# A change to a kernel

A Trainium2 kernel in Tile for eight cores. Each change is traced through the code before it is run; then its result is given, and at the end why.

## The inputs

From the reference program:

~~~python
kernel_name = 'mk_xattn_ffn_d1_seqx_r4_c909bc'
~~~

The reference program's inputs, by name, type and shape, before any split over the cores:

~~~text
x: bfloat16 [8, 256, 512]
ctx_2048: bfloat16 [8, 256, 512]
L0_xattn_Wq: bfloat16 [256, 256]
L0_xattn_bq: bfloat16 [256]
L0_xattn_Wk: bfloat16 [256, 256]
L0_xattn_bk: bfloat16 [256]
L0_xattn_Wv: bfloat16 [256, 256]
L0_xattn_bv: bfloat16 [256]
L0_xattn_Wo: bfloat16 [256, 256]
L0_xattn_bo: bfloat16 [256]
L0_ffn_rms_weight: bfloat16 [512]
L0_ffn_router_w: bfloat16 [512, 8]
L0_ffn_w_gate: bfloat16 [8, 512, 256]
L0_ffn_w_up: bfloat16 [8, 512, 256]
L0_ffn_w_down: bfloat16 [8, 256, 512]
L0_ffn_sw_gate: bfloat16 [512, 256]
L0_ffn_sw_up: bfloat16 [512, 256]
L0_ffn_sw_down: bfloat16 [256, 512]
~~~

## The kernel

This version passes the check below.

~~~python
import contextlib
import concourse.bass as bass
from concourse import mybir
from concourse.masks import make_identity
from concourse.replica_groups import get_hbm_peer
F32 = mybir.dt.float32
BF = mybir.dt.bfloat16
ACT = mybir.ActivationFunctionType
ALU = mybir.AluOpType
PAIR = ("core_a", "core_b")
C, T, E, F = 256, 512, 8, 256
EN = mybir.EngineType
ORDERED = {EN.PE, EN.Activation, EN.DVE, EN.SP, EN.Pool}
SHIFT = 64.0
CHANNEL = 35.75
QMAX, KSUM = 7.0, 80.0
RC_MAX = 1e29
CAP = 64
GROUPS = [list(range(8))]
def input_shard_spec():
    spec = {"x": (PAIR, None, None), "ctx_2048": (PAIR, None, None)}
    for n in ("Wq", "Wk", "Wv", "Wo"):
        spec["L0_xattn_" + n] = ("hbm", None)
    for n in ("bq", "bk", "bv", "bo"):
        spec["L0_xattn_" + n] = ("hbm",)
    return spec
def kernel(tc, ins, outs):
    nc = tc.nc
    out = outs[0]
    with tc.sbuf_pool(name="sb", bufs=1) as sb, tc.psum_pool(name="ps", bufs=1) as ps, tc.manual_schedule(engines=ORDERED):
        tiles = {}
        def sbt(shape, dt, name):
            if name not in tiles:
                tiles[name] = sb.tile(shape, dt, name=name)
            return tiles[name]
        def bank(name, tag="mm", dt=F32, shape=(128, T)):
            return ps.tile(list(shape), dt, name=name, tag=tag, bufs={"s": 3, "av": 1, "mm": 1}[tag])
        stack = contextlib.ExitStack()
        x_sb = [sbt([128, 2, T], BF, f"x_sb{b}") for b in range(2)]
        c_sb = [sbt([128, 2, T], BF, f"c_sb{b}") for b in range(2)]
        xo = sbt([128, 2, T], BF, "xo")
        wn = {k: sbt([128, C], BF, "wn_" + k) for k in "qkvo"}
        brow = sbt([2, C], BF, "brow")
        brow2 = sbt([2, T], BF, "brow2")
        warm = sbt([128, T], BF, "warm")
        nc.vector.memset(warm[:], 0.0)
        nc.vector.memset(brow[:], 0.0)
        ones = sbt([128, 1], BF, "ones")
        nc.gpsimd.memset(ones[:], 1.0)
        nc.vector.memset(brow2[:], 0.0)
        by_head = sbt([128, 128], BF, "by_head")
        nc.vector.memset(by_head[:], 0.0)
        for h in range(4):
            nc.vector.memset(by_head[32 * h : 32 * h + 32, 32 * h : 32 * h + 32], 1.0)
        pm = sbt([128, 2, 2], F32, "pm")
        for j, v in enumerate((1.0 / CHANNEL, -1.0 / CHANNEL, 1e-20, -1e-20)):
            nc.vector.memset(pm[:, j // 2, j % 2 : j % 2 + 1], v)
        def rows(ap):
            return ap.rearrange("(a p) t -> p a t", p=128)
        def load_w(eng, k):
            return eng.dma_start(out=wn[k][:], in_=ins["L0_xattn_W" + k][:, :])
        def row1(n):
            return ins[n][:].rearrange("(o c) -> o c", o=1)
        def behind(d, prior):
            tc.add_manual_dep(d.ins, prior.ins.name, mybir.DependencyInfo(mybir.DependencyClass.Sync, mybir.DependencyReason.DATA), reason="bulk loads behind urgent ones")
        for ct in range(2):
            nc.sync.dma_start(out=x_sb[0][:, ct], in_=ins["x"][0, ct * 128 : ct * 128 + 128, :])
        load_w(nc.sync, "k")
        nc.sync.dma_start(out=c_sb[0][:], in_=rows(ins["ctx_2048"][0]))
        load_w(nc.sync, "q")
        load_w(nc.sync, "v")
        ident = sbt([128, 128], BF, "ident")
        for j, n in enumerate(("L0_xattn_bq", "L0_xattn_bk")):
            nc.gpsimd.dma_start(
                out=brow[j : j + 1, 0:C].rearrange("o (h k) -> o h k", k=32)[:, :, 0:16],
                in_=ins[n][:].rearrange("(o h k) -> o h k", o=1, k=16),
            )
        make_identity(nc, ident[:])
        mhalf = sbt([128, 2], F32, "mhalf")
        nc.gpsimd.memset(mhalf[:], -0.5)
        nc.sync.dma_start(out=x_sb[1][:], in_=rows(ins["x"][1]))
        nc.sync.dma_start(out=c_sb[1][:], in_=rows(ins["ctx_2048"][1]))
        load_w(nc.sync, "o")
        rw = sbt([128, 4, E], BF, "rw")
        wg = sbt([128, 9, 4, F], BF, "wg")
        wu = sbt([128, 9, 4, F], BF, "wu")
        wd = sbt([128, 9, 2, T], BF, "wd")
        nc.sync.dma_start(out=wg[:, 8], in_=rows(ins["L0_ffn_sw_gate"][:, :]))
        nc.sync.dma_start(out=wu[:, 8], in_=rows(ins["L0_ffn_sw_up"][:, :]))
        member = nc.sync.partition_id() % 2
        for b in range(2):
            nc.sync.dma_start(out=xo[:, b], in_=ins["x"][b, bass.ds(member * 128, 128), :])
        nc.sync.dma_start(out=rw[:], in_=rows(ins["L0_ffn_router_w"][:, :]))
        for e0 in range(0, 8, 2):
            for n, t in (("L0_ffn_w_gate", wg), ("L0_ffn_w_up", wu)):
                nc.sync.dma_start(out=t[:, e0 : e0 + 2], in_=ins[n][e0 : e0 + 2].rearrange("e (a p) f -> p e a f", p=128))
        def load_down(prior):
            behind(nc.sync.dma_start(out=wd[:, 8], in_=rows(ins["L0_ffn_sw_down"][:, :])), prior)
            for e0 in range(0, 8, 2):
                nc.sync.dma_start(out=wd[:, e0 : e0 + 2], in_=ins["L0_ffn_w_down"][e0 : e0 + 2].rearrange("e (a p) f -> p e a f", p=128))
        bqk = sbt([128, 2, 2], F32, "bqk")
        bvo = sbt([128, 2], F32, "bvo")
        rmsw = sbt([128, 4], F32, "rmsw")
        v_sb = [sbt([128, 4, 8, 17], BF, f"v_sb{b}") for b in range(2)]
        upto = sbt([128, 128], BF, "upto")
        slots = sbt([128, E, CAP], BF, "slots")
        wcomb = [sbt([128, 128], BF, f"wcomb{b}") for b in range(2)]
        sel = sbt([128, 8, 128], BF, "sel")
        wqT = sbt([128, 2, 2, 4, 32], BF, "wqT")
        wkT = sbt([128, 2, 2, 4, 32], BF, "wkT")
        wvT = sbt([128, 2, 128], BF, "wvT")
        woT = sbt([128, 2, 128], BF, "woT")
        nc.vector.memset(wkT[:, :, :, :, 16:32], 0.0)
        nc.vector.memset(wqT[:, :, :, :, 16:32], 0.0)
        def transpose_w(name, dst, padded, eng, tag):
            pt = bank("wt_ps", tag, BF, (128, 2, 128))
            for ct in range(2):
                nc.tensor.transpose(pt[:, ct], wn[name][:, ct * 128 : ct * 128 + 128], ident[:])
            if padded:
                o = dst[:, :, :, :, 0:16].rearrange("p a g h k -> p a (g h) k")
                i = pt[:].rearrange("p a (gh k) -> p a gh k", k=16)
            else:
                o, i = dst[:], pt[:]
            if eng == "act":
                nc.scalar.copy(out=o, in_=i)
            else:
                nc.vector.tensor_copy(out=o, in_=i)
        xn = x_sb
        ln = {}
        def ln1_stats(b, cts=(0, 1)):
            st = sbt([128, 2, 6], F32, f"st1_{b}")
            mv = sbt([128, 2, 2], F32, f"mv1_{b}")
            ve = sbt([128, 2], F32, f"ve1_{b}")
            r = sbt([128, 2], F32, f"r1_{b}")
            for ct in cts:
                nc.vector.bn_stats(out=st[:, ct], in_=x_sb[b][:, ct])
                nc.vector.bn_aggr(out=mv[:, ct], in_=st[:, ct])
                nc.gpsimd.tensor_scalar(out=ve[:, ct : ct + 1], in0=mv[:, ct, 1:2], scalar1=1e-5, scalar2=None, op0=ALU.add)
                nc.gpsimd.tensor_tensor(out=r[:, ct : ct + 1], in0=ve[:, ct : ct + 1], in1=mhalf[:, 0:1], op=ALU.pow)
            ln[b] = mv, r
        def ln1_apply(b):
            mv, r = ln[b]
            for ct in range(2):
                nc.vector.tensor_scalar(out=xn[b][:, ct], in0=x_sb[b][:, ct], scalar1=mv[:, ct, 0:1], scalar2=r[:, ct : ct + 1], op0=ALU.subtract, op1=ALU.mult)
        qT = [sbt([128, 2, T], BF, f"qT{b}") for b in range(2)]
        kT = [sbt([128, 2, T], BF, f"kT{b}") for b in range(2)]
        pq = {}
        def proj_qk(b, g, j, eng, tag, pre=0):
            src, w = ((xn, wqT), (c_sb, wkT))[j]
            p = pq[b, g, j] = bank("qk_ps", tag)
            for _ in range(pre):
                nc.tensor.matmul(p[:], lhsT=warm[:, 0:128], rhs=warm[:], start=True, stop=True)
            for ct in range(2):
                nc.tensor.matmul(p[:], lhsT=w[:, ct, g].rearrange("p h k -> p (h k)"), rhs=src[b][:, ct], start=ct == 0, stop=ct == 1)
            if eng:
                evac_qk(b, g, j, eng)
        def first_qk(j):
            src, w = ((xn, wqT), (c_sb, wkT))[j]
            p = pq["first", j] = [bank("qk2_ps", tg) for tg in (("s", "s"), ("s", "mm"))[j]]
            for ct in range(2):
                for hf in ((1, 0), (0, 1))[j]:
                    nc.tensor.matmul(p[hf][:, 0:C], lhsT=w[:, ct, 0].rearrange("p h k -> p (h k)"), rhs=src[0][:, ct, hf * C : hf * C + C], start=ct == 0, stop=ct == 1)
        qc = [sbt([128, 2, T], BF, f"qc{b}") for b in range(2)]
        q0 = sbt([128, T], BF, "q0")
        k0 = sbt([128, 128], BF, "k0")
        ka = sbt([128, 128], BF, "ka")
        kmx = sbt([128, 4], F32, "kmx")
        qmx = sbt([128, 4], F32, "qmx")
        k0mx = sbt([128, 1], F32, "k0mx")
        X = mybir.AxisListType.X
        def largest(out_ap, in_ap):
            nc.vector.tensor_reduce(out=out_ap, in_=in_ap, axis=X, op=ALU.max, apply_absolute_value=True)
        def limits(b, g):
            i = 2 * b + g
            largest(kmx[:, i : i + 1], kT[b][:, g])
            lim = sbt([128, 2], F32, f"lim{i}")
            nc.vector.scalar_tensor_tensor(out=lim[:], in0=pm[:, 0], scalar=kmx[:, i : i + 1], in1=pm[:, 1], op0=ALU.mult, op1=ALU.add)
            nc.vector.reciprocal(lim[:], lim[:])
        def hold(b, g):
            lim = sbt([128, 2], F32, f"lim{2 * b + g}")
            nc.vector.tensor_scalar(out=qc[b][:, g], in0=qT[b][:, g], scalar1=lim[:, 0:1], scalar2=lim[:, 1:2], op0=ALU.min, op1=ALU.max)
        def first_k():
            p, bias = pq["first", 1], bqk[:, 1, 0:1]
            nc.scalar.activation(ka[:], p[0][:, 0:128], ACT.Abs, bias=bias)
            nc.scalar.activation(kT[0][:, 0, 0:128], p[0][:, 0:128], ACT.Identity, bias=bias)
        def first_q():
            p, dst, bias = pq["first", 0], qT[0], bqk[:, 0, 0:1]
            bs = bank("bs_ps", "av", F32, (128, 128))
            nc.tensor.matmul(bs[:], lhsT=by_head[:], rhs=ka[:], start=True, stop=True)
            nc.scalar.activation(dst[:, 0, 0:C], p[0][:, 0:C], ACT.Identity, bias=bias)
            nc.vector.tensor_scalar(out=dst[:, 0, C:T], in0=p[1][:, 0:C], scalar1=bias, scalar2=None, op0=ALU.add)
            nc.vector.scalar_tensor_tensor(out=k0[:], in0=bs[:], scalar=KSUM, in1=kT[0][:, 0, 0:128], op0=ALU.is_le, op1=ALU.mult)
            nc.vector.tensor_scalar(out=q0[:], in0=dst[:, 0], scalar1=QMAX, scalar2=-QMAX, op0=ALU.min, op1=ALU.max)
            p, bias = pq["first", 1], bqk[:, 1, 0:1]
            nc.scalar.activation(kT[0][:, 0, 128:C], p[0][:, 128:C], ACT.Identity, bias=bias)
            nc.scalar.activation(kT[0][:, 0, C:T], p[1][:, 0:C], ACT.Identity, bias=bias)
            nc.vector.tensor_reduce(out=k0mx[:], in_=bs[:], axis=X, op=ALU.max)
        def evac_qk(b, g, j, eng):
            p, dst = pq[b, g, j], (qT, kT)[j]
            bias = bqk[:, j, g : g + 1]
            cut = {"act": T, "dve": 0, "both": 264}[eng]
            if cut:
                nc.scalar.activation(dst[b][:, g, 0:cut], p[:, 0:cut], ACT.Identity, bias=bias)
            if cut < T:
                nc.vector.tensor_scalar(out=dst[b][:, g, cut:], in0=p[:, cut:], scalar1=bias, scalar2=None, op0=ALU.add)
        def proj_v(b, tag):
            p = bank("v_ps", tag, F32, (128, 4, 128))
            for st in range(4):
                for ct in range(2):
                    nc.tensor.matmul(p[:, st], lhsT=c_sb[b][:, ct, st * 128 : st * 128 + 128], rhs=wvT[:, ct], start=st == 0 and ct == 0, stop=ct == 1, skip_group_check=True)
            nc.vector.tensor_copy(out=v_sb[b][:, :, :, 0:16], in_=p[:].rearrange("p s (h k) -> p s h k", k=16))
        o_sb = [sbt([128, 4, 8, 16], BF, f"o_sb{b}") for b in range(2)]
        p_sb, a_ps, sc = {}, {}, {}
        rcs = sbt([128, 64 + 6 + 16], F32, "rcs")
        def scores(n):
            b, g, st = n // 8, n // 4 % 2, n % 4
            if st == 0:
                p_sb[b, g] = sb.tile([128, 4, 4, T], BF, name="p_sb", tag="p_sb", bufs=2)
            s2 = [bank("s_ps", "s", F32, (128, 2, T)) for _ in range(2)]
            for h in range(4):
                nc.tensor.matmul(
                    s2[h // 2][:, h % 2],
                    lhsT=(kT[b][32 * h : 32 * h + 32, g, st * 128 : st * 128 + 128] if n else k0[32 * h : 32 * h + 32]),
                    rhs=(qc[b][32 * h : 32 * h + 32, g] if n else q0[32 * h : 32 * h + 32]),
                    start=True,
                    stop=True,
                )
            sc[n] = s2
        def exps(n, units=(0, 1)):
            b, g, st = n // 8, n // 4 % 2, n % 4
            s2 = sc[n]
            for i in units:
                nc.scalar.activation(p_sb[b, g][:, st, 2 * i : 2 * i + 2], s2[i][:], ACT.Exp, bias=-SHIFT, scale=0.25)
        def av(n):
            b, g, st = n // 8, n // 4 % 2, n % 4
            if st == 0:
                a_ps[b, g] = bank("av_ps", "av", F32, (128, 4, 4, 17))
            a = a_ps[b, g]
            for h in range(4):
                for tt in range(4):
                    nc.tensor.matmul(
                        a[:, tt, h],
                        lhsT=p_sb[b, g][:, st, h, tt * 128 : tt * 128 + 128],
                        rhs=v_sb[b][:, st, 4 * g + h],
                        start=st == 0 and h == 0 and tt == 0,
                        stop=st == 3,
                        skip_group_check=True,
                    )
        def o_evac(b, g):
            a = a_ps[b, g]
            i = 16 * (2 * b + g)
            rc = rcs[:, i : i + 16].rearrange("p (a b c) -> p a b c", a=4, c=1)
            nc.vector.tensor_scalar(out=rc, in0=a[:, :, :, 16:17], scalar1=1e-37, scalar2=None, op0=ALU.max)
            nc.vector.reciprocal(rc, rc)
            nc.vector.tensor_tensor(out=o_sb[b][:, :, 4 * g : 4 * g + 4], in0=a[:, :, :, 0:16], in1=rc.to_broadcast([128, 4, 4, 16]), op=ALU.mult)
        oT = [sbt([128, T], BF, f"oT{b}") for b in range(2)]
        peer = [sbt([128, T], BF, f"peer{b}") for b in range(2)]
        gath = {n: sbt([128, 8, w], BF, "g_" + n) for n, w in (("a", T + 2), ("b0", C), ("b1", C))}
        links = {}
        def gather(dst, src, slot):
            cc = links["cc"]
            recv = cc.sems[slot]
            cc.remote_dma_broadcast_einops(dst[:], src[:], remote_sem=recv, repeat="R p f -> S p R f")
            cc.wait_inc(recv, 16, acquire=[dst[:]])
        def swap(dst, src, slot):
            cc = links["cc"]
            recv = cc.sems[slot]
            for arm in tc.SwitchCoreId([EN.Pool]):
                to = get_hbm_peer(arm.pa)
                cc.remote_dma(dst[:], src[:], remote_sem=recv, pid=to.peer_pid, routing_id=to.peer_routing_id, dma_engine_mask=to.peer_dma_mask)
            cc.wait_inc(recv, 16, acquire=[dst[:]])
        x1 = [sbt([128, T], F32, f"x1_{b}") for b in range(2)]
        hT = [sbt([128, 4, 128], BF, f"hT{b}") for b in range(2)]
        wbc = []
        def exchange(b, tag, again=False):
            pt = bank("ot_ps", tag, BF, (128, 4, 128))
            for tt in range(4):
                nc.tensor.transpose(pt[:, tt], o_sb[b][:, tt].rearrange("p h k -> p (h k)"), ident[:])
            nc.vector.tensor_scalar(out=oT[b][:], in0=pt[:].rearrange("p a b -> p (a b)"), scalar1=bvo[:, 0:1], scalar2=None, op0=ALU.add)
            if again:
                gather(links["orc"][:, b], oT[b], b)
            else:
                swap(peer[b], oT[b], b)
        zs, rt, wTs = {}, {}, {}
        def mid_y(b, tag, base=None):
            p = bank("y_ps", tag)
            for j in range(2):
                if base is not None:
                    w, o = woT[:, j], links["orc"][:, b, bass.ds(base + j, 1)].rearrange("p o t -> p (o t)")
                else:
                    w, o = woT[:, bass.ds((mine, other)[j], 1)].rearrange("p o t -> p (o t)"), (oT, peer)[j][b][:]
                nc.tensor.matmul(p[:], lhsT=w, rhs=o, start=j == 0, stop=j == 1)
            ev = nc.vector.scalar_tensor_tensor(out=x1[b][:], in0=p[:], scalar=bvo[:, 1:2], in1=xo[:, b], op0=ALU.add, op1=ALU.add)
            return ev
        def mid_bn(b):
            st = sbt([128, 6], F32, f"st2_{b}")
            mv = sbt([128, 2], F32, f"mv2_{b}")
            nc.vector.bn_stats(out=st[:], in_=x1[b][:])
            nc.vector.bn_aggr(out=mv[:], in_=st[:])
            rb = sbt([128, 1], F32, f"rb_{b}")
            ve = sbt([128, 1], F32, f"ve_{b}")
            nc.gpsimd.tensor_scalar(out=ve[:], in0=mv[:, 1:2], scalar1=1.0 + 1e-6, scalar2=1e-11, op0=ALU.mult, op1=ALU.add)
            nc.gpsimd.tensor_tensor(out=rb[:], in0=ve[:], in1=mhalf[:, 0:1], op=ALU.pow)
            zs[b] = mv, rb
        def mid_z(b):
            mv, rb = zs[b]
            z = sbt([128, T], BF, f"z{b}")
            nc.vector.tensor_scalar(out=z[:], in0=x1[b][:], scalar1=mv[:, 0:1], scalar2=rb[:], op0=ALU.subtract, op1=ALU.mult)
            zs[b] = z
        def mid_h(b, tag):
            z = zs[b]
            pt = bank("ht_ps", tag, BF, (128, 4, 128))
            for dt in range(4):
                nc.tensor.transpose(pt[:, dt], z[:, dt * 128 : dt * 128 + 128], ident[:])
            nc.vector.tensor_tensor(out=hT[b][:], in0=pt[:], in1=rmsw[:].unsqueeze(2).to_broadcast([128, 4, 128]), op=ALU.mult)
        def mid_router(b, tag, late=False):
            lp = bank("lg_ps", tag, F32, (128, E))
            for dt in range(4):
                nc.tensor.matmul(lp[:], lhsT=hT[b][:, dt], rhs=rw[:, dt], start=dt == 0, stop=dt == 3)
            lg = sbt([128, E], F32, f"lg{b}")
            m8 = sbt([128, 8], F32, f"m8{b}")
            nm = sbt([128, 1], F32, f"nm{b}")
            pe = sbt([128, E], F32, f"pe{b}")
            pm = sbt([128, E], F32, f"pm{b}")
            den = sbt([128, 1], F32, f"den{b}")
            nc.vector.tensor_copy(out=lg[:], in_=lp[:])
            nc.vector.max(out=m8[:], in_=lg[:])
            nc.vector.tensor_scalar(out=nm[:], in0=m8[:, 0:1], scalar1=-1.0, scalar2=None, op0=ALU.mult)
            msk = sbt([128, E], BF, f"msk{b}")
            nc.vector.tensor_scalar(out=msk[:], in0=lg[:], scalar1=m8[:, 1:2], scalar2=None, op0=ALU.is_ge)
            rt[b] = lg, m8, pe, pm, den
            if not late:
                mid_router1(b, nm)
            return nm
        def mid_router1(b, nm):
            lg, m8, pe, pm, den = rt[b]
            nc.scalar.activation(pe[:], lg[:], ACT.Exp, bias=nm[:])
        def mid_router2(b):
            lg, m8, pe, pm, den = rt[b]
            nc.vector.scalar_tensor_tensor(out=pm[:], in0=lg[:], scalar=m8[:, 1:2], in1=pe[:], op0=ALU.is_ge, op1=ALU.mult, accum_out=den[:])
            nc.vector.reciprocal(den[:], den[:])
            nc.vector.tensor_scalar(out=wcomb[b][:, 0:E], in0=pm[:], scalar1=den[:], scalar2=0.5, op0=ALU.mult, op1=ALU.mult)
        def mid_w(b, tag):
            wt = bank("wct_ps", tag, BF, (128, 128))
            wT = sbt([128, 128], BF, f"wT{b}")
            nc.tensor.transpose(wt[:], wcomb[b][:], ident[:])
            nc.vector.tensor_copy(out=wT[:], in_=wt[:])
            wTs[b] = wT
        def mid_bc(b, tag):
            wT = wTs[b]
            for e, tg in ((0, tag), (4, "s")):
                p = bank("wb_ps", tg, F32, (128, 4, 128))
                for j in range(4):
                    nc.tensor.matmul(p[:, j], lhsT=sel[:, e + j], rhs=wT[:], start=j == 0, stop=True, skip_group_check=True)
                nc.scalar.copy(out=wbc[b][:, e : e + 4], in_=p[:])
        aT = []
        order = [8, 0, 1, 2, 3, 4, 5, 6, 7]
        def gu_mm(b, es, tag, part=(0, 4), p=None):
            if p is None:
                p = bank("gu_ps", tag, F32, (128, len(es), 4, 128))
            for j, e in enumerate(es):
                for i in range(*part):
                    w = (wg, wu)[i // 2]
                    ft = i % 2
                    for dt in range(4):
                        nc.tensor.matmul(p[:, j, i], lhsT=w[:, e, dt, ft * 128 : ft * 128 + 128], rhs=hT[b][:, dt], start=dt == 0 and i == 0, stop=dt == 3, skip_group_check=True)
            return b, es, p
        def evac_gu(job):
            b, es, p = job
            gv = sb.tile([128, 1, 4, 128], BF, name="gv", tag="gv", bufs=2)
            nc.vector.tensor_copy(out=gv[:], in_=p[:])
            return b, es, gv
        def act(job):
            b, es, p = job[:3]
            k = len(es)
            g = p[:, :, 0:2]
            th = sb.tile([128, 2, 2, 128], BF, name="th", tag="th", bufs=4)[:, 0:k]
            nc.scalar.activation(th, g, ACT.Tanh, scale=0.5)
            gs = g
            if k == 2:
                gs = sb.tile([128, 2, 2, 128], BF, name="gs", tag="gs", bufs=4)[:]
                nc.scalar.copy(out=gs, in_=g)
            return (*job, th, gs)
        def d1(job):
            b, es, p, th, gs = job
            k = len(es)
            t1 = sb.tile([128, k, 2, 128], BF if k == 2 else F32, name="t1", tag="t1%d" % k, bufs=3)[:]
            nc.vector.scalar_tensor_tensor(out=t1, in0=th, scalar=1.0, in1=p[:, :, 2:4], op0=ALU.add, op1=ALU.mult)
            return b, es, gs, t1
        def d2(job, a8=None):
            b, es, gs, t1 = job
            k = len(es)
            if es == [8]:
                nc.vector.scalar_tensor_tensor(out=aT[b][:, 8:9] if a8 is None else a8[b][:], in0=t1, scalar=0.5, in1=gs, op0=ALU.mult, op1=ALU.mult)
                return None
            t2 = sb.tile([128, 2, 2, 128], BF, name="t2", tag="t2", bufs=3)[:, 0:k]
            nc.vector.tensor_tensor(out=t2, in0=t1, in1=gs, op=ALU.mult)
            return b, es, t2
        def d3(job):
            b, es, t2 = job
            k, e0 = len(es), es[0]
            nc.vector.tensor_tensor(out=aT[b][:, e0 : e0 + k], in0=t2, in1=wbc[b][:, e0 : e0 + k].unsqueeze(2).to_broadcast([128, k, 2, 128]), op=ALU.mult)
        ht = [sbt([128, 4, E * CAP], BF, f"ht{b}") for b in range(2)]
        ae = [sbt([128, E, 2, CAP], BF, f"ae{b}") for b in range(2)]
        a8 = [sbt([128, 1, 2, 128], BF, f"a8{b}") for b in range(2)]
        pick = [sbt([128, E, CAP], BF, f"pick{b}") for b in range(2)]
        back = [sbt([128, 4, 128], BF, f"back{b}") for b in range(2)]
        ysb = [sbt([128, 4, T], BF, f"ysb{b}") for b in range(2)]
        def route(b, tag):
            msk = sbt([128, E], BF, f"msk{b}")
            pos = sbt([128, E], F32, f"pos{b}")
            pp = bank("pos_ps", tag, F32, (128, E))
            nc.tensor.matmul(pp[:], lhsT=upto[:], rhs=msk[:], start=True, stop=True)
            nc.vector.tensor_tensor(out=pos[:], in0=pp[:], in1=msk[:], op=ALU.mult)
            nc.vector.tensor_tensor(out=pick[b][:], in0=slots[:], in1=pos[:].unsqueeze(2).to_broadcast([128, E, CAP]), op=ALU.is_equal)
        def crowded(b):
            pos = sbt([128, E], F32, f"pos{b}")
            nc.vector.tensor_scalar(out=rcs[:, 70 + 8 * b : 78 + 8 * b], in0=pos[:], scalar1=RC_MAX / (CAP + 1), scalar2=None, op0=ALU.mult)
        def dispatch_mm(b, half, tag):
            p = bank("dp_ps", tag, F32, (128, 2, E * CAP))
            for j in range(2):
                dt = 2 * half + j
                nc.tensor.matmul(p[:, j], lhsT=zs[b][:, dt * 128 : dt * 128 + 128], rhs=pick[b][:].rearrange("p e s -> p (e s)"), start=True, stop=True)
            return p
        def dispatch_evac(b, half, p, engs):
            for j in range(2):
                dt = 2 * half + j
                if engs[j] == "act":
                    nc.scalar.activation(ht[b][:, dt], p[:, j], ACT.Copy, scale=rmsw[:, dt : dt + 1])
                else:
                    nc.vector.tensor_scalar(out=ht[b][:, dt], in0=p[:, j], scalar1=rmsw[:, dt : dt + 1], scalar2=None, op0=ALU.mult)
        def gs_mm(b, e0, tag="s", k=4):
            p = bank("gs_ps", tag, F32, (128, k, 4, CAP))
            for j in range(k):
                e = e0 + j
                for i in range(4):
                    w = (wg, wu)[i // 2]
                    ft = i % 2
                    for dt in range(4):
                        nc.tensor.matmul(p[:, j, i], lhsT=w[:, e, dt, ft * 128 : ft * 128 + 128], rhs=ht[b][:, dt, e * CAP : e * CAP + CAP], start=j % 2 == 0 and i == 0 and dt == 0, stop=dt == 3, skip_group_check=True)
            return p
        def gs_act(b, e0, p, k=4):
            th = sb.tile([128, 4, 2, CAP], BF, name="th", tag="th", bufs=4)[:, 0:k]
            gs = sb.tile([128, 4, 2, CAP], BF, name="gs", tag="gs", bufs=4)[:, 0:k]
            nc.scalar.activation(th, p[:, :, 0:2], ACT.Tanh, scale=0.5)
            nc.scalar.copy(out=gs, in_=p[:, :, 0:2])
            return th, gs
        def gs_dve(b, e0, p, tg, k=4):
            th, gs = tg
            t1 = sb.tile([128, 4, 2, CAP], BF, name="t1", tag="t12", bufs=3)[:, 0:k]
            nc.vector.scalar_tensor_tensor(out=t1, in0=th, scalar=1.0, in1=p[:, :, 2:4], op0=ALU.add, op1=ALU.mult)
            nc.vector.tensor_tensor(out=ae[b][:, e0 : e0 + k], in0=t1, in1=gs, op=ALU.mult)
        def back_p(b):
            pw = sb.tile([128, E, CAP], BF, name="pw", tag="pw", bufs=1)
            nc.vector.tensor_tensor(out=pw[:], in0=pick[b][:], in1=wcomb[b][:, 0:E].unsqueeze(2).to_broadcast([128, E, CAP]), op=ALU.mult)
            return pw
        def back_t(b, pw, tag):
            pt = bank("bk_ps", tag, BF, (128, 4, 128))
            for i in range(4):
                nc.tensor.transpose(pt[:, i], pw[:, 2 * i : 2 * i + 2].rearrange("p e s -> p (e s)"), ident[:])
            nc.vector.tensor_copy(out=back[b][:], in_=pt[:])
        def down_mm(b, i, tag="s"):
            p = bank("yy_ps", tag, F32, (128, 2, T))
            for j in range(2):
                for ft in range(2):
                    for m in range(2):
                        e = 2 * (i + j) + m
                        nc.tensor.matmul(p[CAP * m : CAP * m + CAP, j], lhsT=ae[b][:, e, ft], rhs=wd[:, e, ft], start=ft == 0, stop=ft == 1, skip_group_check=True)
            return p
        def down_evac(b, i, p, engs):
            for j in range(2):
                if engs[j] == "act":
                    nc.scalar.copy(out=ysb[b][:, i + j], in_=p[:, j])
                else:
                    nc.vector.tensor_copy(out=ysb[b][:, i + j], in_=p[:, j])
        def combine(b, cs, tag, name, parts):
            w = cs.stop - cs.start
            if 8 in parts:
                dn_ps[name] = bank("dn_ps", tag, F32, (128, w))
            dn = dn_ps[name]
            for i in parts:
                if i == 8:
                    for ft in range(2):
                        nc.tensor.matmul(dn[:], lhsT=a8[b][:, 0, ft], rhs=wd[:, 8, ft, cs], start=ft == 0, stop=False)
                else:
                    nc.tensor.matmul(dn[:], lhsT=back[b][:, i], rhs=ysb[b][:, i, cs], start=False, stop=i == 3)
            if 3 in parts:
                finish(b, cs, name, dn)
        def finish(b, cs, name, dn):
            w = cs.stop - cs.start
            o = sbt(list(gath[name].shape[::2]), BF, "o_" + name)
            nc.vector.tensor_tensor(out=o[:, 0:w], in0=dn[:], in1=x1[b][:, cs], op=ALU.add)
            send(b, gath[name], o, cs, {"a": 2, "b0": 3, "b1": 4}[name])
        def send(b, dst, src, cols, slot):
            gather(dst, src, slot)
            o = out.rearrange("(i b) (m p) t -> b m p i t", b=2, p=128)
            for m in range(2):
                nc.sync.dma_start(out=o[b, m][:, :, cols], in_=dst[:, :, 0 : cols.stop - cols.start].rearrange("p (i m) t -> p i m t", m=2)[:, :, m, :])
        dn_ps = {}
        def down(b, cs, tag, name, es=order):
            w = cs.stop - cs.start
            if es[0] == order[0]:
                dn_ps[name] = bank("dn_ps", tag, F32, (128, w))
            dn = dn_ps[name]
            for e in es:
                for ft in range(2):
                    nc.tensor.matmul(dn[:], lhsT=aT[b][:, e, ft], rhs=wd[:, e, ft, cs], start=e == order[0] and ft == 0, stop=e == order[-1] and ft == 1)
            if es[-1] == order[-1]:
                finish(b, cs, name, dn)
        def busy(k, tag):
            p = bank("busy_ps", tag)
            for _ in range(k):
                nc.tensor.matmul(p[:], lhsT=warm[:, 0:128], rhs=warm[:], start=True, stop=True)
        mine = nc.tensor.snap(nc.tensor.partition_id() % 2)
        other = nc.tensor.snap(1 - mine)
        busy(4, "av")
        transpose_w("k", wkT, True, "act", "mm")
        ln1_stats(0)
        busy(1, "av")
        pt = bank("b_ps", "mm", BF, (128, 2, 2))
        for i in range(2):
            nc.tensor.transpose(pt[:, i], brow[:, i * 128 : i * 128 + 128], ident[0:2, 0:2])
        nc.vector.tensor_copy(out=bqk[:], in_=pt[:].rearrange("p g j -> p j g"))
        transpose_w("q", wqT, True, "act", "s")
        first_qk(1)
        ln1_apply(0)
        first_k()
        first_qk(0)
        first_q()
        for b in range(2):
            nc.gpsimd.memset(v_sb[b][:, :, :, 16:17], 1.0)
            nc.gpsimd.memset(wcomb[b][:], 0.0)
        nc.gpsimd.dma_start(out=brow2[0:1, 0:128], in_=row1("L0_xattn_bv"))
        nc.gpsimd.dma_start(out=brow2[0:1, 128:C], in_=row1("L0_xattn_bo"))
        nc.gpsimd.dma_start(out=brow2[1:2, :], in_=row1("L0_ffn_rms_weight"))
        nc.gpsimd.memset(upto[:], 1.0)
        nc.gpsimd.affine_select(out=upto[:], in_=upto[:], pattern=[[1, 128]], base=0, channel_multiplier=-1, compare_op=ALU.is_ge, fill=0.0)
        nc.gpsimd.iota(slots[:], pattern=[[0, E], [1, CAP]], base=1, channel_multiplier=0, allow_small_or_imprecise_dtypes=True)
        nc.gpsimd.memset(sel[:], 1.0)
        nc.gpsimd.affine_select(out=sel[:], in_=sel[:], pattern=[[-1, 8], [0, 128]], base=0, channel_multiplier=1, compare_op=ALU.is_equal, fill=0.0)
        def biases2(tag):
            pt = bank("b_ps", tag, BF, (128, 264))
            for ct in range(2):
                nc.tensor.transpose(pt[:, ct * 128 : ct * 128 + 128], wn["o"][:, ct * 128 : ct * 128 + 128], ident[:])
            for i in range(4):
                nc.tensor.transpose(pt[:, 256 + 2 * i : 258 + 2 * i], brow2[:, i * 128 : i * 128 + 128], ident[0:2, 0:2])
            b = pt[:, 256:264].rearrange("p (i j) -> p i j", j=2)
            nc.vector.tensor_copy(out=woT[:], in_=pt[:, 0:256].rearrange("p (a c) -> p a c", a=2))
            nc.vector.tensor_copy(out=bvo[:], in_=b[:, 0:2, 0])
            nc.vector.tensor_copy(out=rmsw[:], in_=b[:, :, 1])
        def fill(n):
            if n == 0:
                limits(0, 0)
                hold(0, 0)
                transpose_w("v", wvT, False, "dve", "av")
                proj_qk(0, 1, 1, "dve", "mm")
            if n == 1:
                proj_v(0, "av")
                limits(0, 1)
            if n == 2:
                proj_qk(0, 1, 0, "dve", "mm", 1)
                hold(0, 1)
                ln1_stats(1, (0,))
            if n in (3, 4, 5):
                g, j = {3: (0, 1), 4: (1, 1), 5: (0, 0)}[n]
                proj_qk(1, g, j, "dve", "mm", n < 5)
            if n == 3:
                ln1_stats(1, (1,))
            if n == 4:
                ln1_apply(1)
            if n == 5:
                limits(1, 0)
            if n == 6:
                hold(1, 0)
                proj_v(1, "mm")
            if n == 7:
                proj_qk(1, 1, 0, "dve", "mm")
            if n in (8, 12):
                if n == 12:
                    busy(1, "mm")
                    mid_h(0, "mm")
                av(n - 1)
                o_evac((n - 1) // 8, (n - 1) // 4 % 2)
            if n == 8:
                biases2("mm")
            if n == 9:
                exchange(0, "av")
                limits(1, 1)
                hold(1, 1)
                busy(3, "mm")
            if n == 10:
                load_down(mid_y(0, "mm"))
                mid_bn(0)
                largest_q(0)
            if n == 11:
                mid_z(0)
                largest_q(1)
                busy(2, "mm")
            if n == 13:
                G[8] = evac_gu(gu_mm(0, [8], "mm"))
            if n == 14:
                G["nm"] = mid_router(0, "mm", True)
                largest_q(2)
            if n == 15:
                route(0, "mm")
        def largest_q(i):
            largest(qmx[:, i : i + 1], qT[i // 2][:, i % 2])
            if i == 0:
                nc.vector.tensor_scalar(out=rcs[:, 64:65], in0=qmx[:, 0:1], scalar1=RC_MAX / QMAX, scalar2=None, op0=ALU.mult)
                nc.vector.tensor_scalar(out=rcs[:, 65:66], in0=k0mx[:], scalar1=RC_MAX / KSUM, scalar2=None, op0=ALU.mult)
            if i == 3:
                nc.vector.scalar_tensor_tensor(out=rcs[:, 66:70], in0=kmx[:], scalar=RC_MAX / CHANNEL, in1=qmx[:], op0=ALU.mult, op1=ALU.mult)
        def unsafe_flag():
            m = sbt([128, 1], F32, "flag")
            nc.vector.tensor_reduce(out=m[:], in_=rcs[:], axis=X, op=ALU.max)
            oa = sbt([128, T + 2], BF, "o_a")
            nc.vector.tensor_scalar(out=oa[:, T : T + 2], in0=m[:].to_broadcast([128, 2]), scalar1=0.99 * RC_MAX, scalar2=None, op0=ALU.is_gt)
        def any_unsafe():
            fr = sbt([128, 1], BF, "fl_r")
            fi = sbt([1, 1], mybir.dt.int32, "fl_i")
            nc.vector.tensor_reduce(out=fr[:], in_=gath["a"][:, :, T], axis=mybir.AxisListType.X, op=ALU.max)
            p = bank("fl_ps", "mm", F32, (1, 1))
            nc.tensor.matmul(p[:], lhsT=fr[:], rhs=ones[:], start=True, stop=True)
            nc.vector.tensor_copy(out=fi[:], in_=p[:])
            return nc.values_load(fi[0:1, 0:1], min_val=0, max_val=256)
        def safe_attention(b):
            for g in range(2):
                for h in range(4):
                    for tt in range(4):
                        s = bank("f_s", "s")
                        nc.tensor.matmul(s[:], lhsT=qT[b][32 * h : 32 * h + 32, g, tt * 128 : tt * 128 + 128], rhs=kT[b][32 * h : 32 * h + 32, g], start=True, stop=True)
                        nm = sb.tile([128, 1], F32, name="f_nm", tag="f_nm", bufs=2)
                        nc.vector.tensor_reduce(out=nm[:], in_=s[:], axis=mybir.AxisListType.X, op=ALU.max)
                        nc.vector.tensor_scalar(out=nm[:], in0=nm[:], scalar1=-0.25, scalar2=None, op0=ALU.mult)
                        pr = sb.tile([128, T], BF, name="f_pr", tag="f_pr", bufs=2)
                        nc.scalar.activation(pr[:], s[:], ACT.Exp, bias=nm[:], scale=0.25)
                        pt = bank("f_pt", "s", BF, (128, 4, 128))
                        for st in range(4):
                            nc.tensor.transpose(pt[:, st], pr[:, st * 128 : st * 128 + 128], ident[:])
                        pT = sb.tile([128, 4, 128], BF, name="f_pT", tag="f_pT", bufs=2)
                        nc.vector.tensor_copy(out=pT[:], in_=pt[:])
                        a = bank("f_a", "av", F32, (128, 17))
                        for st in range(4):
                            nc.tensor.matmul(a[:], lhsT=pT[:, st], rhs=v_sb[b][:, st, 4 * g + h], start=st == 0, stop=st == 3)
                        rc = sb.tile([128, 1], F32, name="f_rc", tag="f_rc", bufs=2)
                        nc.vector.reciprocal(rc[:], a[:, 16:17])
                        nc.vector.tensor_scalar(out=o_sb[b][:, tt, 4 * g + h], in0=a[:, 0:16], scalar1=rc[:], scalar2=None, op0=ALU.mult)
        def again():
            spare = [sb.tile([128, 4, 4, T], BF, name="p_sb", tag="p_sb", bufs=2)[:].rearrange("p a b t -> p (a b t)") for _ in range(2)]
            links["orc"] = spare[0].rearrange("p (b r t) -> p b r t", b=2, r=8)
            aT[:] = [spare[1][:, 0:2304].rearrange("p (e f t) -> p e f t", e=9, f=2)] * 2
            wbc[:] = [spare[1][:, 2304:3328].rearrange("p (e t) -> p e t", e=8)] * 2
            with tc.collective(replica_groups=GROUPS, shared_outs=[links["orc"], *(t[:] for t in gath.values())], sems=5) as cc:
                links["cc"] = cc
                for b in range(2):
                    safe_attention(b)
                    exchange(b, "mm", True)
                    mid_y(b, "mm", nc.tensor.snap((nc.tensor.partition_id() // 2) * 2))
                    mid_bn(b)
                    mid_z(b)
                    mid_h(b, "mm")
                    mid_router(b, "mm")
                    mid_router2(b)
                    mid_w(b, "mm")
                    mid_bc(b, "mm")
                    d2(d1(act(gu_mm(b, [8], "s"))))
                    for e in range(0, 8, 2):
                        d3(d2(d1(act(gu_mm(b, [e, e + 1], "s")))))
                    if b == 0:
                        down(0, slice(0, T), "av", "a")
                    else:
                        down(1, slice(0, C), "av", "b0")
                        down(1, slice(C, T), "mm", "b1")
        G = {}
        links["cc"] = stack.enter_context(tc.collective(replica_groups=GROUPS, shared_outs=[t[:] for t in (*peer, *gath.values())], sems=5))
        for n in range(16):
            if n % 4 == 3:
                av(n - 2)
            scores(n)
            if n > 1 and n % 4 in (0, 2):
                av(n - 2)
            exps(n)
            fill(n)
            if n == 4:
                av(n - 1)
                o_evac(0, 0)
        av(14)
        D = [dispatch_mm(0, 0, "s"), None]
        mid_router1(0, G["nm"])
        dispatch_evac(0, 0, D[0], ("act", "act"))
        av(15)
        D[1] = dispatch_mm(0, 1, "s")
        o_evac(1, 1)
        dispatch_evac(0, 1, D[1], ("act", "dve"))
        exchange(1, "av")
        mid_router2(0)
        G[8] = act(G[8])
        pw = back_p(0)
        P0 = gs_mm(0, 0)
        t0 = gs_act(0, 0, P0)
        back_t(0, pw, "mm")
        d2(d1(G[8]), a8)
        P1 = gs_mm(0, 4)
        t1 = gs_act(0, 4, P1)
        gs_dve(0, 0, P0, t0)
        mid_y(1, "mm")
        mid_bn(1)
        gs_dve(0, 4, P1, t1)
        Y0 = down_mm(0, 0)
        mid_z(1)
        mid_h(1, "mm")
        down_evac(0, 0, Y0, ("act", "act"))
        Y1 = down_mm(0, 2)
        down_evac(0, 2, Y1, ("act", "act"))
        mid_router(1, "mm")
        G[8] = gu_mm(1, [8], "s")
        route(1, "mm")
        mid_router2(1)
        D = [dispatch_mm(1, 0, "s"), dispatch_mm(1, 1, "s")]
        G[8] = act(G[8])
        dispatch_evac(1, 0, D[0], ("act", "dve"))
        dispatch_evac(1, 1, D[1], ("act", "dve"))
        largest_q(3)
        crowded(0)
        crowded(1)
        unsafe_flag()
        combine(0, slice(0, T), "av", "a", [8, 0, 1, 2, 3])
        P0 = gs_mm(1, 0)
        t0 = gs_act(1, 0, P0)
        d2(d1(G[8]), a8)
        pw = back_p(1)
        back_t(1, pw, "mm")
        gs_dve(1, 0, P0, t0)
        P1 = gs_mm(1, 4)
        t1 = gs_act(1, 4, P1)
        gs_dve(1, 4, P1, t1)
        Y0 = down_mm(1, 0)
        down_evac(1, 0, Y0, ("act", "dve"))
        combine(1, slice(0, C), "av", "b0", [8])
        combine(1, slice(C, T), "mm", "b1", [8])
        Y1 = down_mm(1, 2)
        combine(1, slice(0, C), "av", "b0", [0, 1])
        combine(1, slice(C, T), "mm", "b1", [0, 1])
        down_evac(1, 2, Y1, ("act", "dve"))
        combine(1, slice(0, C), "av", "b0", [2, 3])
        combine(1, slice(C, T), "mm", "b1", [2, 3])
        stack.close()
        with tc.If(any_unsafe() > 0):
            again()
~~~

## The check

Each version is built for the chip and then run in the instruction-level simulator with its race detector on. The run must end, and the outputs must be finite and agree with the reference within bounds. A version can fail by a data race, a semaphore race, a deadlock, NaN or inf, wrong values, a read of memory that it has not written, or a refusal by the build. The simulator fills memory that was never written with NaN and refuses most reads of bytes that still belong to an earlier tile. Tile gives a tile its slot at its first write; tiles of one tag take their slots in the order in which the code first writes them, while other ready work may be reordered; a deadlock over slots is found when the kernel is built. The race detector takes semaphore waits and drains, with what follows from them, as order. Queue order serves between TensorE's matmuls and transposes, except in the row-tile case below; on another engine it does not order a compute instruction's write after an earlier compute instruction's read, whatever the distance. It also counts as data races, when nothing orders them, two engines on one PSUM bank and 32-partition quadrant, reads included; two matmuls from different row tiles of one tiling mode into one bank and quadrant; and two Pool instructions in which different Q7 cores both read or both write the same 16 partitions, the cores being counted from each operand's start partition. A wait on an engine's compute instruction covers its earlier compute instructions. Most reads of SBUF or PSUM bytes last written under another tensor's name are refused, padding included.

## Change 1, to the kernel above

~~~diff
--- before.py
+++ after.py
@@ -416,22 +416,19 @@
         def crowded(b):
             pos = sbt([128, E], F32, f"pos{b}")
             nc.vector.tensor_scalar(out=rcs[:, 70 + 8 * b : 78 + 8 * b], in0=pos[:], scalar1=RC_MAX / (CAP + 1), scalar2=None, op0=ALU.mult)
-        def dispatch_mm(b, half, tag):
-            p = bank("dp_ps", tag, F32, (128, 2, E * CAP))
-            for j in range(2):
-                dt = 2 * half + j
+        def dispatch(b, dts, tag, engs):
+            p = bank("dp_ps", tag, F32, (128, len(dts), E * CAP))
+            for j, dt in enumerate(dts):
                 nc.tensor.matmul(p[:, j], lhsT=zs[b][:, dt * 128 : dt * 128 + 128], rhs=pick[b][:].rearrange("p e s -> p (e s)"), start=True, stop=True)
-            return p
-        def dispatch_evac(b, half, p, engs):
-            for j in range(2):
-                dt = 2 * half + j
+            for j, dt in enumerate(dts):
                 if engs[j] == "act":
                     nc.scalar.activation(ht[b][:, dt], p[:, j], ACT.Copy, scale=rmsw[:, dt : dt + 1])
                 else:
                     nc.vector.tensor_scalar(out=ht[b][:, dt], in0=p[:, j], scalar1=rmsw[:, dt : dt + 1], scalar2=None, op0=ALU.mult)
-        def gs_mm(b, e0, tag="s", k=4):
-            p = bank("gs_ps", tag, F32, (128, k, 4, CAP))
-            for j in range(k):
+        def gs_mm(b, e0, js=(0, 4), p=None):
+            if p is None:
+                p = bank("gs_ps", "s", F32, (128, 4, 4, CAP))
+            for j in range(*js):
                 e = e0 + j
                 for i in range(4):
                     w = (wg, wu)[i // 2]
@@ -439,17 +436,19 @@
                     for dt in range(4):
                         nc.tensor.matmul(p[:, j, i], lhsT=w[:, e, dt, ft * 128 : ft * 128 + 128], rhs=ht[b][:, dt, e * CAP : e * CAP + CAP], start=j % 2 == 0 and i == 0 and dt == 0, stop=dt == 3, skip_group_check=True)
             return p
-        def gs_act(b, e0, p, k=4):
+        def gs_act(p, js=(0, 4)):
+            k = js[1] - js[0]
             th = sb.tile([128, 4, 2, CAP], BF, name="th", tag="th", bufs=4)[:, 0:k]
             gs = sb.tile([128, 4, 2, CAP], BF, name="gs", tag="gs", bufs=4)[:, 0:k]
-            nc.scalar.activation(th, p[:, :, 0:2], ACT.Tanh, scale=0.5)
-            nc.scalar.copy(out=gs, in_=p[:, :, 0:2])
+            nc.scalar.activation(th, p[:, js[0] : js[1], 0:2], ACT.Tanh, scale=0.5)
+            nc.scalar.copy(out=gs, in_=p[:, js[0] : js[1], 0:2])
             return th, gs
-        def gs_dve(b, e0, p, tg, k=4):
+        def gs_dve(b, e0, p, tg, js=(0, 4)):
             th, gs = tg
+            k = js[1] - js[0]
             t1 = sb.tile([128, 4, 2, CAP], BF, name="t1", tag="t12", bufs=3)[:, 0:k]
-            nc.vector.scalar_tensor_tensor(out=t1, in0=th, scalar=1.0, in1=p[:, :, 2:4], op0=ALU.add, op1=ALU.mult)
-            nc.vector.tensor_tensor(out=ae[b][:, e0 : e0 + k], in0=t1, in1=gs, op=ALU.mult)
+            nc.vector.scalar_tensor_tensor(out=t1, in0=th, scalar=1.0, in1=p[:, js[0] : js[1], 2:4], op0=ALU.add, op1=ALU.mult)
+            nc.vector.tensor_tensor(out=ae[b][:, e0 + js[0] : e0 + js[1]], in0=t1, in1=gs, op=ALU.mult)
         def back_p(b):
             pw = sb.tile([128, E, CAP], BF, name="pw", tag="pw", bufs=1)
             nc.vector.tensor_tensor(out=pw[:], in0=pick[b][:], in1=wcomb[b][:, 0:E].unsqueeze(2).to_broadcast([128, E, CAP]), op=ALU.mult)
@@ -459,20 +458,20 @@
             for i in range(4):
                 nc.tensor.transpose(pt[:, i], pw[:, 2 * i : 2 * i + 2].rearrange("p e s -> p (e s)"), ident[:])
             nc.vector.tensor_copy(out=back[b][:], in_=pt[:])
-        def down_mm(b, i, tag="s"):
-            p = bank("yy_ps", tag, F32, (128, 2, T))
-            for j in range(2):
+        def down_mm(b, i, js=(0, 2), p=None):
+            if p is None:
+                p = bank("yy_ps", "s", F32, (128, 2, T))
+            for j in range(*js):
                 for ft in range(2):
                     for m in range(2):
                         e = 2 * (i + j) + m
                         nc.tensor.matmul(p[CAP * m : CAP * m + CAP, j], lhsT=ae[b][:, e, ft], rhs=wd[:, e, ft], start=ft == 0, stop=ft == 1, skip_group_check=True)
             return p
-        def down_evac(b, i, p, engs):
-            for j in range(2):
-                if engs[j] == "act":
-                    nc.scalar.copy(out=ysb[b][:, i + j], in_=p[:, j])
-                else:
-                    nc.vector.tensor_copy(out=ysb[b][:, i + j], in_=p[:, j])
+        def down_evac(b, i, j, p, eng):
+            if eng == "act":
+                nc.scalar.copy(out=ysb[b][:, i + j], in_=p[:, j])
+            else:
+                nc.vector.tensor_copy(out=ysb[b][:, i + j], in_=p[:, j])
         def combine(b, cs, tag, name, parts):
             w = cs.stop - cs.start
             if 8 in parts:
@@ -597,12 +596,15 @@
                 largest_q(1)
                 busy(2, "mm")
             if n == 13:
-                G[8] = evac_gu(gu_mm(0, [8], "mm"))
+                G["nm"] = mid_router(0, "mm", True)
+                G[8] = gu_mm(0, [8], "mm", (0, 2))
+                route(0, "av")
+                G[8] = evac_gu(gu_mm(0, [8], "mm", (2, 4), G[8][2]))
             if n == 14:
-                G["nm"] = mid_router(0, "mm", True)
-                largest_q(2)
+                dispatch(0, (0,), "mm", ("dve",))
             if n == 15:
-                route(0, "mm")
+                dispatch(0, (1,), "mm", ("dve",))
+                dispatch(0, (2, 3), "s", ("dve", "act"))
         def largest_q(i):
             largest(qmx[:, i : i + 1], qT[i // 2][:, i % 2])
             if i == 0:
@@ -685,63 +687,70 @@
                 av(n - 1)
                 o_evac(0, 0)
         av(14)
-        D = [dispatch_mm(0, 0, "s"), None]
         mid_router1(0, G["nm"])
-        dispatch_evac(0, 0, D[0], ("act", "act"))
         av(15)
-        D[1] = dispatch_mm(0, 1, "s")
         o_evac(1, 1)
-        dispatch_evac(0, 1, D[1], ("act", "dve"))
+        P0 = gs_mm(0, 0, (0, 2))
+        G[8] = act(G[8])
         exchange(1, "av")
         mid_router2(0)
-        G[8] = act(G[8])
+        gs_mm(0, 0, (2, 4), P0)
         pw = back_p(0)
-        P0 = gs_mm(0, 0)
-        t0 = gs_act(0, 0, P0)
+        t0 = gs_act(P0)
+        d2(d1(G[8]), a8)
+        P1 = gs_mm(0, 4, (0, 2))
+        gs_dve(0, 0, P0, t0)
         back_t(0, pw, "mm")
-        d2(d1(G[8]), a8)
-        P1 = gs_mm(0, 4)
-        t1 = gs_act(0, 4, P1)
-        gs_dve(0, 0, P0, t0)
         mid_y(1, "mm")
         mid_bn(1)
-        gs_dve(0, 4, P1, t1)
+        gs_mm(0, 4, (2, 4), P1)
+        t1 = gs_act(P1)
+        combine(0, slice(0, T), "av", "a", [8])
         Y0 = down_mm(0, 0)
         mid_z(1)
+        down_evac(0, 0, 0, Y0, "act")
+        down_evac(0, 0, 1, Y0, "act")
         mid_h(1, "mm")
-        down_evac(0, 0, Y0, ("act", "act"))
+        mid_router(1, "mm")
+        gs_dve(0, 4, P1, t1)
         Y1 = down_mm(0, 2)
-        down_evac(0, 2, Y1, ("act", "act"))
-        mid_router(1, "mm")
+        down_evac(0, 2, 0, Y1, "act")
+        down_evac(0, 2, 1, Y1, "act")
+        route(1, "mm")
+        combine(0, slice(0, T), "av", "a", [0, 1])
         G[8] = gu_mm(1, [8], "s")
-        route(1, "mm")
-        mid_router2(1)
-        D = [dispatch_mm(1, 0, "s"), dispatch_mm(1, 1, "s")]
-        G[8] = act(G[8])
-        dispatch_evac(1, 0, D[0], ("act", "dve"))
-        dispatch_evac(1, 1, D[1], ("act", "dve"))
+        dispatch(1, (0, 1), "s", ("act", "dve"))
+        dispatch(1, (2, 3), "s", ("act", "dve"))
         largest_q(3)
         crowded(0)
         crowded(1)
         unsafe_flag()
-        combine(0, slice(0, T), "av", "a", [8, 0, 1, 2, 3])
-        P0 = gs_mm(1, 0)
-        t0 = gs_act(1, 0, P0)
-        d2(d1(G[8]), a8)
+        combine(0, slice(0, T), "av", "a", [2, 3])
+        G[8] = act(G[8])
+        mid_router2(1)
         pw = back_p(1)
         back_t(1, pw, "mm")
+        P0 = gs_mm(1, 0)
+        t0 = gs_act(P0)
+        d2(d1(G[8]), a8)
+        P1 = gs_mm(1, 4, (0, 2))
         gs_dve(1, 0, P0, t0)
-        P1 = gs_mm(1, 4)
-        t1 = gs_act(1, 4, P1)
-        gs_dve(1, 4, P1, t1)
+        t1 = gs_act(P1, (0, 2))
+        gs_mm(1, 4, (2, 4), P1)
         Y0 = down_mm(1, 0)
-        down_evac(1, 0, Y0, ("act", "dve"))
+        t2 = gs_act(P1, (2, 4))
+        gs_dve(1, 4, P1, t1, (0, 2))
         combine(1, slice(0, C), "av", "b0", [8])
         combine(1, slice(C, T), "mm", "b1", [8])
-        Y1 = down_mm(1, 2)
+        Y1 = down_mm(1, 2, (0, 1))
+        down_evac(1, 0, 0, Y0, "act")
+        gs_dve(1, 4, P1, t2, (2, 4))
+        down_evac(1, 0, 1, Y0, "dve")
+        down_mm(1, 2, (1, 2), Y1)
+        down_evac(1, 2, 0, Y1, "act")
         combine(1, slice(0, C), "av", "b0", [0, 1])
         combine(1, slice(C, T), "mm", "b1", [0, 1])
-        down_evac(1, 2, Y1, ("act", "dve"))
+        down_evac(1, 2, 1, Y1, "dve")
         combine(1, slice(0, C), "av", "b0", [2, 3])
         combine(1, slice(C, T), "mm", "b1", [2, 3])
         stack.close()
~~~

### Trace

1. The hunks, in diff order.
 - `dispatch` replaces `dispatch_mm` and `dispatch_evac`. It writes a PSUM tile (128, len(dts), 512) F32 and `ht[b][:, dt]`.
 - `gs_mm`, `gs_act` and `gs_dve` gain a range `js`. They touch tag "s" tiles and the tags th, gs and t12, then `ae`.
 - `down_mm` gains `js` and `p`, and `down_evac` handles one `j`. They touch tag "s" and `ysb`.
 - `fill(13..15)`: the router moves to 13, `gu_mm` is split around `route(0, "av")`, dispatch of batch 0 moves into 14 and 15, and the line `largest_q(2)` goes.
 - The tail is reordered, and `combine(0, ...)` is split into [8], [0, 1] and [2, 3] on "av".

2. `dispatch`. Is each tile within its banks? With `dts=(0,)` the tile is 512 F32 = 2048 bytes, one bank, which suits "mm". With two entries it is two banks, which suits an "s" slot of (128, 2, T). The three tags take 3·2+1+1 = 8 banks. Each matmul has `start=True, stop=True` on a bank of its own. The batch 0 calls cover dt 0, 1 and (2, 3); the batch 1 calls cover (0, 1) and (2, 3). All four columns of `ht` are written, and `rmsw` dates from n=8.

3. `gs_mm` in parts. One j is 4·64·4 = 1024 bytes, so j 0, 1 share the first bank and j 2, 3 the second. `start=j % 2 == 0 and i == 0 and dt == 0` fires at j=0 and j=2, once per bank. The Trainium skill's PSUM page says that `first_mm` clears bits over the whole bank and that later matmuls onto clear bits overwrite. Part (2, 4) therefore opens its own bank and leaves the first bank alone. On batch 1, `gs_act(P1, (0, 2))` reads the first bank while `gs_mm(1, 4, (2, 4), P1)` writes the second, so no bank is shared.

4. `gs_dve(b, e0, p, tg, js)`. With js=(2, 4) and e0=4 it writes `ae[1][:, 6:8]` from `p[:, 2:4, 2:4]`, with th and gs cut to k=2. The shapes agree. With js=(0, 2) it writes 4:6. `down_mm(1, 2, (0, 1))` uses e=4, 5 after that write, and `(1, 2)` uses e=6, 7 after the second.

5. `fill(13)`: does the split `gu_mm` keep its accumulation? `(0, 2)` has `start` at i=0, dt=0, which clears the bank. `(2, 4)` gets the same tile through `G[8][2]` with no start and overwrites on clear bits. `route(0, "av")` between them uses another bank, so nothing clears these bits.

6. Is "av" free at n=13? At n=12 the code runs `av(n - 1)`, that is av(11), and `o_evac(1, 0)`, the last read of `a_ps[1, 0]`. `a_ps[1, 1]` is first written by av(12), which the loop runs at n=14 (`n % 4 in (0, 2)`). The `pp` tile fits between, and its only reader, the multiply into `pos`, comes before. The input `msk` is now written by `mid_router` just before. This suspicion closes.

7. Slots of tag "s" in the tail, taken as a strict rotation of three. For batch 1 the order is gu, dispatch(0, 1), dispatch(2, 3), P0, P1, Y0, Y1. P0 needs the slot of gu, whose last reader is `d2(d1(G[8]), a8)`, printed after `gs_mm(1, 0)`. Can that be a cycle? `d1` needs the Tanh of `act(G[8])`, issued earlier on ScalarE, and the VectorE work ahead of it (`mid_router2`, `back_p`, the copy of `back_t`) needs, of PE's work, only what is issued before P0. None waits for P0, so there is no cycle. Y0 takes the slot of dispatch(2, 3), whose evacuations precede it. Y1 takes that of P0, read last by `gs_dve(1, 0, P0, t0)`, also earlier.

8. Tag "av" in the tail: `exchange(1, "av")` follows `o_evac(1, 1)`. `combine(0, ..., [8])` takes the bank and holds it until `finish` at [2, 3], and no other "av" tile is opened between. The "b0" tile comes after. On "mm", the tiles follow one another with each evacuation ahead of the next first write. The accumulation in `dn` starts at ft=0 of part 8 and the later parts have `start=False`. The inputs `back[0]` and `ysb[0]` precede each part.

9. The removed line in `fill(14)`: `largest_q(2)`. Who else makes that write? `largest_q(i)` runs `largest(qmx[:, i : i + 1], qT[i // 2][:, i % 2])`. The calls left are `largest_q(0)` at n=10, `largest_q(1)` at n=11 and `largest_q(3)` in the tail. They fill columns 0, 1 and 3 of `qmx = sbt([128, 4], F32, "qmx")`. No memset touches `qmx`, and no added line of the diff calls `largest_q(2)`. Column 2 therefore has no writer.

10. Is column 2 read? For i == 3 the code runs `nc.vector.scalar_tensor_tensor(out=rcs[:, 66:70], in0=kmx[:], scalar=RC_MAX / CHANNEL, in1=qmx[:], op0=ALU.mult, op1=ALU.mult)`. `in1=qmx[:]` takes all four columns on every partition. The other operand is whole: `limits` writes `kmx` at i = 0, 1, 2, 3, at n=0, 1, 5 and 9. The read of column 2 is thus a read of four bytes per partition that nothing wrote, NaN in the simulator, on every core and every schedule.

11. Where would the value go? `rcs[:, 68]` would become NaN, and `unsafe_flag` takes `nc.vector.tensor_reduce(out=m[:], in_=rcs[:], ...)` over it and compares it into `oa[:, T : T + 2]`. That column goes out with the gather "a", and `any_unsafe` branches on it. The payload columns 0:T do not use it, so the outputs themselves may stay finite. The fault lies in the read and its NaN along the way.

12. Forecast. The slot, bank and flag changes close in steps 2 to 8, so the build should end. The certain fault is the missing `largest_q(2)`: `largest_q(3)` reads column 2 of `qmx`, which has never been written. The first sign is expected at that VectorE instruction, as a read of unwritten memory; a report of the NaN it produces is the nearest alternative.

Verdict before the run: it reads memory that it has not written, or goes out of bounds (chance of passing: 4 in 100).

### Result

The version read memory that it had not written, or went out of bounds.

~~~text
concourse.bass_interp.WorkerFailure: Worker process crashed during simulation: 5 (exit code 1), 6 (exit code 1), 7 (exit code 1)
Worker 5 raised RuntimeError: Attempt to read data for sbuf tensor qmx_193 (id: 51) accessed memory that's partially uninitialized
(The other workers' errors are in this exception's `raised`, and on stderr.)
~~~

## Trying a fix

Steps 9 and 10 already found it: worker 5's partially uninitialized `qmx_193` is column 2 of `qmx`, whose only writer was the removed `largest_q(2)`. A repair has to supply that write before `largest_q(3)`; n=14 is its old place, long after `qT[1][:, 0]` is filled at n=5.

~~~diff
--- before.py
+++ after.py
@@ -603,4 +603,5 @@
             if n == 14:
                 dispatch(0, (0,), "mm", ("dve",))
+                largest_q(2)
             if n == 15:
                 dispatch(0, (1,), "mm", ("dve",))
~~~

All four columns of `qmx` are then written before `in1=qmx[:]` reads them, so `rcs[:, 66:70]` is whole. The restored reduction touches only SBUF and waits only for `qT[1]`, so it adds no slot or bank demand and no cycle. The remaining risk is a second fault in the reordered tail that the early stop hid; its slots, banks and inputs recount clean, which leaves that risk small. Chance of passing: 90 in 100.

The patched version passed the check.

The run confirms that restoring `largest_q(2)` is enough for the check; the patched version was not run on a chip. It cures the fault and gives up no part of the change. The forecast's "waits only for `qT[1]`" is false: on VectorE the reduction also queues behind the evacuation of `dispatch(0, (0,), "mm", ("dve",))`. Any place after n=5 and ahead of `largest_q(3)` would supply the column.

## Why change 1 failed

The deciding rule is the stated check: most reads of memory that was never written are refused, this VectorE read of `qmx` included. The missing writer comes from the code. In the first kernel the call at n=14 protected this whole-tile read.

A chip could be harmed too (inferred, not run): whatever bytes the column holds would enter `rcs[:, 68:69]` and so the flag. The guard for batch 1, group 0 could call `again()` without need, or miss a case that needs it.

The trace in hindsight. The forecast of the trace was right, and steps 9 and 10 decided it. The patched version keeps the split `gu_mm`, the "av" tile of `route(0, "av")` and the slot order of step 7, and it passed as a whole; no run tested one of those hunks alone. The strict slot rotation in step 7 is an assumption that the pass does not prove. Step 12 left open whether a NaN report might come instead; the refusal of the read came first.

To carry over. When a reordering drops a call that fills one column of a shared tile, list the columns the remaining calls write and compare them with any later read of the whole tile.
